# Order of the left-over and wide value products, and their waits, in the windowed attention's accumulation on the Tensor engine

A Trainium2 kernel in raw Bass, reviewed for correctness before it was run.

## The reference

~~~python
import numpy as np
import jax
import jax.numpy as jnp
def _softmax(x, axis=-1):
    return jax.nn.softmax(x, axis=axis)
def _gelu(x):
    return jax.nn.gelu(x, approximate=True)
def _silu(x):
    return jax.nn.silu(x)
def _sigmoid(x):
    return jax.nn.sigmoid(x)
def _layernorm(x, axis=-1, eps=1e-05):
    m = jnp.mean(x, axis=axis, keepdims=True)
    v = jnp.var(x, axis=axis, keepdims=True)
    return (x - m) / jnp.sqrt(v + eps)
def _scatter_add(tgt, idx, src, axis=0):
    return tgt.at[idx].add(src)
def _segment_sum(src, seg, n):
    return jax.ops.segment_sum(src, seg, n)
kernel_name = 'mk_flamingo_gated_d1_seqx_r4_2e12b6'
def setup_inputs(seed: int=0):
    np.random.seed(seed)
    _w = jnp.asarray
    def _rec_inputs():
        import jax
        import jax.numpy as jnp
        _rk = jax.random.key(seed)
        x = -0.0002928 + 1 * jax.random.normal(jax.random.fold_in(_rk, 1), (2, 512, 256), jnp.float32)
        _lenS = 512 - jax.random.randint(jax.random.fold_in(_rk, 7), (2,), 0, max(1, 512 // 4) + 1, jnp.int32)
        _lenS2 = 1024 - jax.random.randint(jax.random.fold_in(_rk, 8), (2,), 0, max(1, 1024 // 4) + 1, jnp.int32)
        _ctx_1024P = jax.random.normal(jax.random.fold_in(_rk, 11), (2, 16, 256), jnp.float32)
        _ctx_1024c = jax.random.dirichlet(jax.random.fold_in(_rk, 511), 0.3 * jnp.ones((16,), jnp.float32), (2, 1024))
        _ctx_1024t = jnp.einsum('bsk,bkd->bsd', _ctx_1024c, _ctx_1024P)
        _ctx_1024t = _ctx_1024t * jax.lax.rsqrt(jnp.mean(jnp.square(_ctx_1024t)) + 1e-12) * 0.953939
        ctx_1024 = -1.39393e-06 + 0.999914 * (_ctx_1024t + 0.3 * jax.random.normal(jax.random.fold_in(_rk, 611), (2, 1024, 256), jnp.float32))
        _validS = jnp.arange(512)[None, :] < _lenS[:, None]
        _validS2 = jnp.arange(1024)[None, :] < _lenS2[:, None]
        _causal = jnp.tril(jnp.ones((512, 512), dtype=bool))
        mask_BxSxS2_bk1 = jnp.broadcast_to(_validS2[:, None, :], (2, 512, 1024))
        _g = jax.random.normal(jax.random.fold_in(_rk, 9001), (2, 1), jnp.float32)
        _g = jnp.sign(_g) * jnp.maximum(jnp.abs(_g), 1.0) + (_g == 0) * 1.0
        g_xattn = _g[0]
        g_ffn = _g[1]
        return (x, ctx_1024, mask_BxSxS2_bk1, g_xattn, g_ffn)
    x, ctx_1024, mask_BxSxS2_bk1, g_xattn, g_ffn = _rec_inputs()
    def _L0_xattn_setup():
        import jax, jax.numpy as jnp
        import numpy as np
        DIM = 256
        HEADS = 16
        DIM_HEAD = 64
        INNER = HEADS * DIM_HEAD
        B, N = (2, 512)
        key = jax.random.key(seed)
        ks = jax.random.split(key, 8)
        q = jax.random.normal(ks[0], (B, N, DIM), dtype=jnp.float32)
        k = jax.random.normal(ks[1], (B, N, DIM), dtype=jnp.float32)
        v = jax.random.normal(ks[2], (B, N, DIM), dtype=jnp.float32)
        causal = jnp.triu(jnp.ones((N, N), dtype=jnp.bool_), k=1)
        mask = jnp.broadcast_to(causal, (B, N, N))
        s = 0.02
        Wq = jax.random.normal(ks[3], (DIM, INNER), dtype=jnp.float32) * s
        Wk = jax.random.normal(ks[4], (DIM, INNER), dtype=jnp.float32) * s
        Wv = jax.random.normal(ks[5], (DIM, INNER), dtype=jnp.float32) * s
        Wo = jax.random.normal(ks[6], (INNER, DIM), dtype=jnp.float32) * s
        bo = jnp.zeros((DIM,), dtype=jnp.float32)
        return {'q': q, 'k': k, 'v': v, 'mask': mask, 'Wq': Wq, 'Wk': Wk, 'Wv': Wv, 'Wo': Wo, 'bo': bo}
    _L0_xattn_all = _L0_xattn_setup()
    _L0_xattn_in = {k: v for k, v in _L0_xattn_all.items() if k in ('Wq', 'Wk', 'Wv', 'Wo', 'bo')}
    del _L0_xattn_all
    def _L0_ffn_setup():
        import jax, jax.numpy as jnp
        import numpy as np
        H = 256
        I = 256
        E = 8
        key = jax.random.key(seed)
        ks = jax.random.split(key, 8)
        s = 0.02
        x = jax.random.normal(ks[0], (4, 512, H), dtype=jnp.float32)
        Wg = jax.random.normal(ks[1], (H, E), dtype=jnp.float32) * s
        bg = jnp.zeros((E,), dtype=jnp.float32)
        W1 = jax.random.normal(ks[2], (E, H, I), dtype=jnp.float32) * s
        b1 = jnp.zeros((E, I), dtype=jnp.float32)
        W2 = jax.random.normal(ks[3], (E, I, H), dtype=jnp.float32) * s
        b2 = jnp.zeros((E, H), dtype=jnp.float32)
        return {'x': x, 'Wg': Wg, 'bg': bg, 'W1': W1, 'b1': b1, 'W2': W2, 'b2': b2}
    _L0_ffn_all = _L0_ffn_setup()
    _L0_ffn_in = {k: v for k, v in _L0_ffn_all.items() if k in ('Wg', 'bg', 'W1', 'b1', 'W2', 'b2')}
    del _L0_ffn_all
    return {'x': x, 'ctx_1024': ctx_1024, 'mask_BxSxS2_bk1': mask_BxSxS2_bk1, 'g_xattn': g_xattn, 'g_ffn': g_ffn, 'L0_xattn_Wq': _L0_xattn_in['Wq'], 'L0_xattn_Wk': _L0_xattn_in['Wk'], 'L0_xattn_Wv': _L0_xattn_in['Wv'], 'L0_xattn_Wo': _L0_xattn_in['Wo'], 'L0_xattn_bo': _L0_xattn_in['bo'], 'L0_ffn_Wg': _L0_ffn_in['Wg'], 'L0_ffn_bg': _L0_ffn_in['bg'], 'L0_ffn_W1': _L0_ffn_in['W1'], 'L0_ffn_b1': _L0_ffn_in['b1'], 'L0_ffn_W2': _L0_ffn_in['W2'], 'L0_ffn_b2': _L0_ffn_in['b2']}
def reference(x, ctx_1024, mask_BxSxS2_bk1, g_xattn, g_ffn, L0_xattn_Wq, L0_xattn_Wk, L0_xattn_Wv, L0_xattn_Wo, L0_xattn_bo, L0_ffn_Wg, L0_ffn_bg, L0_ffn_W1, L0_ffn_b1, L0_ffn_W2, L0_ffn_b2):
    import jax
    import jax.numpy as jnp
    def _L0_xattn_ref(q, k, v, mask, Wq, Wk, Wv, Wo, bo):
        import jax, jax.numpy as jnp
        import numpy as np
        DIM = 256
        HEADS = 16
        DIM_HEAD = 64
        INNER = HEADS * DIM_HEAD
        B, N = (2, 512)
        h, d = (HEADS, DIM_HEAD)
        scale = d ** (-0.5)
        b, n, _ = q.shape
        def heads_split(x):
            return x.reshape(b, -1, h, d).transpose(0, 2, 1, 3)
        qh = heads_split(q @ Wq)
        kh = heads_split(k @ Wk)
        vh = heads_split(v @ Wv)
        dots = jnp.einsum('bhid,bhjd->bhij', qh, kh) * scale
        mask_value = -jnp.finfo(dots.dtype).max
        dots = jnp.where(mask[:, None, :, :], mask_value, dots)
        attn = jax.nn.softmax(dots, axis=-1)
        out = jnp.einsum('bhij,bhjd->bhid', attn, vh)
        out = out.transpose(0, 2, 1, 3).reshape(b, n, h * d)
        out = out @ Wo + bo
        return out
    def _L0_ffn_ref(x, Wg, bg, W1, b1, W2, b2):
        import jax, jax.numpy as jnp
        import numpy as np
        H = 256
        I = 256
        E = 8
        B, S, Hd = x.shape
        xf = x.reshape(-1, Hd)
        logits = xf @ Wg + bg
        gates = jax.nn.softmax(logits, axis=-1)
        idx = jnp.argmax(gates, axis=-1)
        h = jax.nn.gelu(jnp.einsum('th,ehi->tei', xf, W1) + b1, approximate=False)
        y = jnp.einsum('tei,eih->teh', h, W2) + b2
        out = jnp.take_along_axis(y, idx[:, None, None], axis=1)[:, 0, :]
        return out.reshape(B, S, Hd)
    x = x + jnp.tanh(g_xattn[0]) * _L0_xattn_ref(_layernorm(x, axis=-1), ctx_1024, ctx_1024, mask_BxSxS2_bk1, L0_xattn_Wq, L0_xattn_Wk, L0_xattn_Wv, L0_xattn_Wo, L0_xattn_bo)
    x = x + jnp.tanh(g_ffn[0]) * _L0_ffn_ref(_layernorm(x, axis=-1), L0_ffn_Wg, L0_ffn_bg, L0_ffn_W1, L0_ffn_b1, L0_ffn_W2, L0_ffn_b2)
    return x
_drawn_inputs = setup_inputs
def setup_inputs(seed=0):
    import zlib
    import numpy as np
    out = dict(_drawn_inputs(seed))
    spreads = {'L0_xattn_bo': (0.0, 0.1),
     'L0_ffn_bg': (0.0, 0.1),
     'L0_ffn_b1': (0.0, 0.476),
     'L0_ffn_b2': (0.0, 0.1)}
    factors = {'L0_xattn_Wq': 7.689, 'L0_xattn_Wk': 7.007}
    for name, (base, spread) in spreads.items():
        noise = np.random.default_rng([zlib.crc32(name.encode()), seed]).standard_normal(out[name].shape)
        drawn = base * np.exp(spread * noise) if base else spread * noise
        out[name] = jnp.asarray(drawn.astype(out[name].dtype))
    for name, factor in factors.items():
        out[name] = (out[name] * factor).astype(out[name].dtype)
    return out
~~~

## The kernel before

This version failed with a data race:

~~~text
PsumBankConflict: PSUM bank conflict (core 0): PE WRITE(o_bank) and the earlier Activation READ(o_bank) both use PSUM bank 6, partitions 0-31, and nothing orders them: the earlier instruction is Activation instruction #49 and engine PE is only synchronized with Activation instructions through #44. Two engines may not access one 2048-byte PSUM bank within the same 32-partition quadrant at the same time, reads included and whether or not their bytes overlap (here partitions 0-127 on Activation and 0-63 on PE): the bank is one single-ported RAM per partition and the hardware does not arbitrate. On trn2 the NEFF runs to completion and NRT reports TRAINIUM_NC_ERROR_TYPE_PSUM_COLLISION (NRT_EXEC_COMPLETED_WITH_ERR, code 1004), a colliding read can return corrupted data and a colliding Activation or DVE write is mostly dropped; measured for every pairing of a PE write, an Activation read or write and a DVE read or write in one block, clean across quadrants and across banks. Order the two with a semaphore wait, or put them on different banks. (neuron-cc's scheduler fences such pairs, in a pass concourse does not run; Tile serializes the accesses to each PSUM bank.)
Prior Instruction I-1932 : ACT TensorCopy wait:S[ptrans_ready_first]>=2 out=[dt.float32@pT_set+1024:[[2048, 128], [64, 2], [128, 2], [1, 64]]] in=[dt.float32@o_bank_set+256:[[1024, 128], [512, 2], [1, 128]]]  update:S[pT_act_first]++1
[cut]
~~~

Parts that the change does not touch are left out, as marked.

~~~python
from contextlib import ExitStack
import math
import concourse.bass as bass
from concourse import mybir
ALU = mybir.AluOpType
ACT = mybir.ActivationFunctionType
AX = mybir.AxisListType
F32 = mybir.dt.float32
BF16 = mybir.dt.bfloat16
I32 = mybir.dt.int32
U8 = mybir.dt.uint8
U16 = mybir.dt.uint16
P = 128
EPS = 1e-5
class Visit:
    def __init__(self, sem, kind):
        self.s_ctx = sem(f"s_ctx_{kind}")
        self.ctxT_ps = sem(f"ctxT_ps_{kind}")
        self.ctxT_ready = sem(f"ctxT_ready_{kind}")
        self.k_ps = sem(f"k_ps_{kind}")
        self.k_act = sem(f"k_act_{kind}")
        self.k_dve = sem(f"k_dve_{kind}")
# ... lines 23 to 31 left out
        self.ptrans_ready = sem(f"ptrans_ready_{kind}")
        self.pT_act = sem(f"pT_act_{kind}")
        self.pT_dve = sem(f"pT_dve_{kind}")
        self.o_ready = sem(f"o_ready_{kind}")
        self.o_act = sem(f"o_act_{kind}")
# ... lines 37 to 65 left out
def flamingo_kernel(nc, x, ctx_in, mask, g_xattn, g_ffn, wq, wk, wv, wo, bo, wg, bg, w1, b1, w2, b2, out):
    B, N, D = x.shape
    S = ctx_in.shape[1]
    INNER = wq.shape[1]
    DH = 64
    H = INNER // DH
    E, _, I = w1.shape
    SCALE = DH ** -0.5
    BIG = 3.3e38
    LARGEST = 3.4e38
    DC = D // P
    IC = I // P
    QT = N // P
    TT = B * QT
    T = B * N
    CK = 256
    KT = CK // P
    NC = S // CK
    KB = 32
    NB = S // KB
    WB = 5
    WK = WB * KB
    M = INNER // P
    PER = 2 * M
    KU = M // 2
    VU = KT * INNER // 512
    AHEAD = 2
    PB = 4
    CH = T // P
    STEPS = CH - 2
    NV = 8
    RW = D + 4
    MEAN, VAR, RSTD, TOKEN = D, D + 1, D + 2, D + 3
    NOWHERE = T
    LEFT_E = P // QT
    sorted_rows = nc.dram_tensor("sorted_rows", [E * CH * P, RW], F32, kind="Internal").ap()
    with ExitStack() as stack:
        def sb(name, shape, dt=F32):
            return stack.enter_context(nc.sbuf_tensor(name, shape, dt))
        def sem(name):
            return stack.enter_context(nc.semaphore(name))
# ... lines 107 to 160 left out
        k_sb = sb("k_sb", [P, M, CK])
        v_sb = sb("v_sb", [P, KT, INNER])
        maskneg = sb("maskneg", [P, QT, CK], BF16)
        probs = sb("probs", [P, PB, 2, 2, CK])
# ... lines 165 to 184 left out
        ROUTED = ((0, QT), (QT, QT // 2), (QT + QT // 2, QT // 2))
# ... lines 186 to 204 left out
        s_bank = [stack.enter_context(nc.psum_tensor(f"s_bank{i}", [P, 2, 512], F32)) for i in range(2)]
        t_bank = stack.enter_context(nc.psum_tensor("t_bank", [P, 2, 512], F32))
        o_bank = stack.enter_context(nc.psum_tensor("o_bank", [P, 2, 512], F32))
        bank = [pair[:, i] for pair in (s_bank[0], s_bank[1], t_bank, o_bank) for i in range(2)]
        s_x = [None] + [sem(f"s_x{b}") for b in range(1, B)]
        s_x_tile = [sem(f"s_x_tile{q}") for q in range(QT)]
# ... lines 211 to 279 left out
        slot_ready = sem("slot_ready")
        head_rows = [slice(r * DH, (r + 1) * DH) for r in range(2)]
        def hT_bank(p):
            return bank[2 + p % 2]
        V_ORDER = (0, 2, 3, 1)
# ... lines 285 to 288 left out
        def v_dst(v):
            half = INNER // 512
            return v_sb[:, v // half, (v % half) * 512:(v % half + 1) * 512], bank[4 + v]
        WIDE = P
        LEFT = WK - WIDE
        JOBS = M
        HALF = N // 2
# ... lines 296 to 298 left out
        pT_flat = pT[:].rearrange("p a h k n -> p (a h k n)")
        wide_pT = pT_flat[:, 0:4 * HALF].rearrange("p (a h n) -> p a h n", a=2, h=2)
        left_pT = pT_flat[:, 4 * HALF:5 * HALF]
        wide_of_row_half = wide_pT.rearrange("p a h (i r n) -> p r (a h i) n", i=2, r=2)
        left_of_row_half = left_pT.rearrange("p (i r n) -> p r i n", i=2, r=2)
        left_probs = pT_flat[:, 5 * HALF:7 * HALF].rearrange("p (s i r) -> p s i r", s=PB // 2, i=2)
        window_probs = probs[:].rearrange("p s i h k -> p s (i h k)")[:, :, 0:6 * WIDE]
        def window_part(u, i, h):
            at = 3 * WIDE * i + WK * h
            return window_probs[:, u % PB, at:at + WK]
        def window_wide(u):
            return window_probs[:, u % PB, :].rearrange("p (n k) -> p n k", n=4)[:, :, 0:WIDE]
# ... lines 311 to 319 left out
        LAST = NB - WB
# ... lines 321 to 326 left out
        def window_v_dst(v):
            return v_sb[:, 0, v * 512:(v + 1) * 512], bank[(4, 6)[v]]
        v_left = v_sb[:, 1, 0:INNER // 2].rearrange("p (g h d) -> p g h d", h=2, d=DH)
        left_rows = [slice(s * LEFT, (s + 1) * LEFT) for s in range(4)]
        def o_dst(slot, u):
# ... lines 332 to 334 left out
        def _(sp):
# ... lines 336 to 446 left out
            with sp.If(sp.value_load(one_each[0:1, 0:1], min_val=0, max_val=1) > 0):
                rest(False)
            with sp.Else():
                rest(True)
        @block.gpsimd
        def _(pool):
# ... lines 453 to 462 left out
            nc.gpsimd.iota(tile_start[:], pattern=[[P, STEPS]], base=2 * P, channel_multiplier=0,
                           allow_small_or_imprecise_dtypes=True)
            nc.gpsimd.iota(chunk_row[:], pattern=[[CH * P, E]], base=0, channel_multiplier=0,
                           allow_small_or_imprecise_dtypes=True)
            nc.gpsimd.iota(tile_second[:], pattern=[[1, NV]], base=2, channel_multiplier=0,
                           allow_small_or_imprecise_dtypes=True)
            nc.gpsimd.iota(tile_no[:], pattern=[[1, NV]], base=0, channel_multiplier=0,
                           allow_small_or_imprecise_dtypes=True)
            nc.gpsimd.iota(block_no[:], pattern=[[1, NB]], base=0, channel_multiplier=0,
                           allow_small_or_imprecise_dtypes=True)
            nc.gpsimd.iota(block_left[:], pattern=[[1, NB]], base=-NB, channel_multiplier=0,
                           allow_small_or_imprecise_dtypes=True)
            nc.gpsimd.iota(e_before[:], pattern=[[-1, E], [1, E]], base=0, channel_multiplier=0,
                           allow_small_or_imprecise_dtypes=True)
            nc.gpsimd.memset(before[:], 1.0).then_inc(pool_step, 1)
            pool.wait_ge(pool_step, 2)
# ... lines 479 to 507 left out
            def put_out(g, p):
                pool.wait_ge(experts[g].y_taken, p + 1)
                nc.gpsimd.indirect_dma_start(out=out_rows, in_=srow[g][:, p, 0:D], in_offset=None,
                                             out_offset=bass.IndirectOffsetOnAxis(
                                                 ap=srow[g][:, p, TOKEN:RW].bitcast(I32), axis=0),
                                             bounds_check=last_row, oob_is_err=False).then_inc(s_out, 16)
            def normalise(S, g, keys, also):
                for u in range(PER):
# ... lines 516 to 521 left out
            def normalise_window(b, also):
                for u in range(PER):
# ... lines 524 to 526 left out
                    nc.gpsimd.tensor_tensor(window_wide(u), window_wide(u), r.rearrange("p i h -> p (i h)")
                                            .unsqueeze(2).broadcast_to([P, 4, WIDE]), ALU.mult).then_inc(first.pn_ready, 1)
                    nc.gpsimd.tensor_tensor(left_probs[:, job % 2, :, a * DH:(a + 1) * DH]
                                            .rearrange("p i (h k) -> p i h k", h=2), window_left(u),
                                            r.unsqueeze(3).broadcast_to([P, 2, 2, LEFT]), ALU.mult).then_inc(first.pn_ready, 1)
# ... lines 532 to 599 left out
            with pool.If(pool.value_load(one_each[0:1, 1:2], min_val=0, max_val=1) > 0):
                rest(True)
            with pool.Else():
                rest(False)
        @block.scalar
        def _(act):
# ... lines 606 to 654 left out
            def take_exp(S, g, u, sums, tiles=(0, 1)):
                m, j = u // 2, u % 2
                for i in tiles:
                    act.wait_ge(S.negm_ready, 4 * g + (4 * u + 2 * i + 2))
                    for h in range(2):
                        at = (slice(None), 2 * j + i, slice(2 * m + h, 2 * m + h + 1))
                        last = nc.scalar.activation(probs[:, u % PB, i, h, :], probs[:, u % PB, i, h, :], ACT.Exp,
                                                    bias=sums[0][at], scale=-1.0, accum_out=sums[1][at])
                if i == 1:
                    last.then_inc(S.probs_ready, 1)
            def take_pT(S, g, u):
                act.wait_ge(S.ptrans_ready, g * 2 + (2 * u + 1))
                if u >= 2:
                    act.wait_ge(S.o_ready, g + (u - 1))
                nc.scalar.copy(pT[:, u % 2, 0].rearrange("p t n -> p (t n)"), bank[4]).then_inc(S.pT_act, 1)
            def take_o(S, g, u, slot):
                act.wait_ge(S.o_ready, g + (u + 1))
# ... lines 672 to 679 left out
            def window_exp(b, u):
                m, j = unit_of(u)
                for i in range(2):
                    act.wait_ge(first.negm_ready, 4 * b * PER + (4 * u + 2 * i + 2))
                    for h in range(2):
                        at = (slice(None), 2 * j + i, slice(2 * m + h, 2 * m + h + 1))
                        last = nc.scalar.activation(window_part(u, i, h), window_part(u, i, h), ACT.Exp,
                                                    bias=negm_run[at], scale=-1.0, accum_out=l_run[at])
                last.then_inc(first.probs_ready, 1)
            def job_pT_left(b, job):
                act.wait_ge(first.ptrans_ready, 2 * (b * JOBS + job) + 2)
                if job >= 1:
                    act.wait_ge(first.o_ready, b * JOBS + job)
                nc.scalar.copy(left_of_row_half, o_bank[:, :, HALF:HALF + P].rearrange("p r (i n) -> p r i n", i=2))\
                    .then_inc(first.pT_act, 1)
            def attend_window(b, fill, also):
                if b > 0:
# ... lines 697 to 703 left out
                nc.scalar.copy(*window_v_dst(0)).then_inc(first.v_act, 1)
                for job in range(JOBS):
                    if job + 1 < JOBS:
                        for u in (2 * job + 2, 2 * job + 3):
                            window_exp(b, u)
# ... lines 709 to 766 left out
            def gelu(X, p, bias):
# ... lines 768 to 770 left out
                for ic in range(IC):
                    at = slice(ic * P, (ic + 1) * P)
                    last = nc.scalar.activation(hT[:, p % 2, at], hT_bank(p)[:, at], ACT.Gelu, bias=bias(ic))
                last.then_inc(X.hT_ready, 1)
            def expert_bias(e):
# ... lines 776 to 852 left out
            with act.If(one > 0):
                rest(False)
            with act.Else():
                rest(True)
        @block.vector
        def _(dve):
# ... lines 859 to 971 left out
            def route_logits(r):
                R = routes[r]
                at, tiles = ROUTED[r][0] % QT, ROUTED[r][1]
                shape = [P, tiles, E]
                if r == 0:
                    logits = bank[5][:, 2 * P:3 * P].rearrange("p (t e) -> p t e", e=LEFT_E)[:, :, 0:E]
                else:
                    logits = bank[5][:, at * E:(at + tiles) * E].rearrange("p (t e) -> p t e", e=E)
                dve.wait_ge(logit_ps, r + 2)
                then(nc.vector.tensor_reduce(R.lmax[:], logits, AX.X, ALU.max))
# ... lines 982 to 990 left out
            def route_earlier(r):
                R = routes[r]
# ... lines 993 to 996 left out
            def route_rank(r):
                R = routes[r]
# ... lines 999 to 1008 left out
            def route_place(r):
                R = routes[r]
# ... lines 1011 to 1055 left out
            def take_y(g, p):
                X = experts[g]
# ... lines 1058 to 1083 left out
            def take_pT(S, g, u):
                dve.wait_ge(S.ptrans_ready, g * 2 + (2 * u + 2))
                if u >= 2:
                    dve.wait_ge(S.o_ready, g + (u - 1))
                nc.vector.tensor_copy(pT[:, u % 2, 1].rearrange("p t n -> p (t n)"), bank[5]).then_inc(S.pT_dve, 1)
            def take_o(S, g, u, slot):
                dve.wait_ge(S.o_ready, g + (u + 1))
                nc.vector.tensor_copy(*o_dst(slot, u)).then_inc(S.o_dve, 1)
            def window_max(b, u, tiles=(0, 1)):
                m, j = unit_of(u)
                if tiles[0] == 0:
                    if u >= PB:
                        dve.wait_ge(first.ptrans_ready, 2 * (b * JOBS + (u - PB) // 2) + 2)
                    dve.wait_ge(first.scores_ready, b * PER + (u + 1))
                for i in tiles:
# ... lines 1099 to 1111 left out
            def job_pT_wide(b, job):
                dve.wait_ge(first.ptrans_ready, 2 * (b * JOBS + job) + 1)
                if job >= 1:
                    dve.wait_ge(first.o_ready, b * JOBS + job)
                nc.vector.tensor_copy(wide_of_row_half, t_bank[:].rearrange("p r (u n) -> p r u n", n=DH)).then_inc(first.pT_dve, 1)
            def job_o(b, job):
                quad, j = job // 2, job % 2
                dve.wait_ge(first.o_ready, b * JOBS + job + 1)
                nc.vector.tensor_copy(oT[:, b, 2 * quad:2 * quad + 2, j * HALF:(j + 1) * HALF],
                                      o_bank[:, :, 0:HALF]).then_inc(first.o_dve, 1)
            def take_left_v(b):
                dve.wait_ge(first.v_ps, b * 3 + 3)
                for h in range(2):
                    last = nc.vector.tensor_scalar(v_left[:, :, h, :], bank[7][:, 0:256].rearrange("p (g d) -> p g d", d=DH),
                                                   of_slot[:, h:h + 1], None, ALU.mult)
                last.then_inc(first.v_dve, 1)
            def attend_window(b, w, fill, also):
# ... lines 1129 to 1151 left out
                take_left_v(b)
                for job in range(JOBS):
                    if 1 <= job < JOBS - 1:
                        window_max(b, 2 * job + 2, (0,))
                    if job >= 1:
                        window_sum(b, 2 * job + 1)
                    if 1 <= job < JOBS - 1:
                        window_max(b, 2 * job + 2, (1,))
                        window_max(b, 2 * job + 3)
                    elif job == JOBS - 1:
                        fill(0)
                    if job >= 1:
                        job_o(b, job - 1)
                    if job + 1 < JOBS:
                        window_sum(b, 2 * job + 2)
                    job_pT_wide(b, job)
                    also(job)
                fill(1)
                job_o(b, JOBS - 1)
                fill(2)
                fill(3)
# ... lines 1173 to 1237 left out
            def later_visits(b):
                dve.reg_mov(left, dve.value_load(visit[0:1, b, 0:1], min_val=1, max_val=NC))
                dve.reg_add(left, left, -1)
                with dve.Fori(0, NC - 1) as i:
                    with dve.If(dve.snap(left) > 0):
# ... lines 1243 to 1262 left out
                        def widen(m):
                            for a, w in enumerate((w_old, w_new)):
                                last = nc.vector.tensor_copy(w_wide[:, m % 2, a], w[:, :, 2 * m:2 * m + 2]
                                                             .unsqueeze(3).broadcast_to([P, QT, 2, DH]))
                            last.then_inc(merge_w, 1)
                        widen(0)
# ... lines 1269 to 1356 left out
            with dve.If(one > 0):
                rest(False)
            steps[0], stds[0] = so_far
            with dve.Else():
                rest(True)
        @block.tensor
        def _(pe):
            pe.sem_inc(later.ctxT_ps, 1)
            def keep_busy(count):
                for _ in range(count):
                    nc.tensor.matmul(bank[0][:, 0:P], ones[:], ones[:], start=True, stop=True)
            pe.wait_ge(ident_ready, 2)
            keep_busy(7)
# ... lines 1370 to 1392 left out
            def visit_sums():
                pe.wait_ge(visit_part, B)
                nc.tensor.matmul(bank[6][0:1, 0:B * NB], ones[:, 0:1], visit_p[:].rearrange("p b c -> p (b c)"),
                                 start=True, stop=True).then_inc(visit_ps, 1)
            early_context()
            keep_busy(4)
# ... lines 1399 to 1426 left out
                for c in range(DC):
                    last = nc.tensor.transpose(xt2_bank(tt)[:, c * P:(c + 1) * P], xn2[:, tt, c * P:(c + 1) * P],
                                               ident[:])
                last.then_inc(xt2_ps, 1)
            LAST_ROUTED = tuple(at + tiles - 1 for at, tiles in ROUTED)
            def tile_logits(tt):
                pe.wait_ge(xt2_sb, tt + 1)
                at = slice((tt % QT) * E, (tt % QT + 1) * E)
                for first_tile, tiles in ROUTED:
                    if tt == first_tile:
                        q = tt % QT
                        nc.tensor.matmul(bank[5][:, q * E:(q + tiles) * E].rearrange("p (t e) -> p t e", e=E),
                                         ones[0:1, :], bg_sb[0:1, 0:E].unsqueeze(1).broadcast_to([1, tiles, E]),
                                         start=True, stop=False)
                for c in range(DC):
                    last = nc.tensor.matmul(bank[5][:, at], xnT[:, c, tt * P:(tt + 1) * P], wg_sb[:, c, 0:E], start=False,
                                            stop=(tt in LAST_ROUTED and c == DC - 1))
                if tt in LAST_ROUTED:
                    last.then_inc(logit_ps, 1)
            def batch_logits():
                pe.wait_ge(xt2_sb, QT)
                by_tile = [bank[5][t * LEFT_E:(t + 1) * LEFT_E, P:2 * P] for t in range(QT)]
                for t in range(QT):
                    nc.tensor.matmul(by_tile[t], bg_sb[0:1, :], ones[0:1, :], start=True, stop=False)
                for c in range(DC):
                    for t in range(QT):
                        last = nc.tensor.matmul(by_tile[t], wg_sb[:, c, :], xnT[:, c, t * P:(t + 1) * P], start=False,
                                                stop=(c == DC - 1))
                last.then_inc(logit_ps, 1)
            def batch_logits_back():
                pe.wait_ge(logitT_taken, 1)
                nc.tensor.transpose(bank[5][:, 2 * P:3 * P], logitT[:], ident[:]).then_inc(logit_ps, 1)
            def ranks(r):
                pe.wait_ge(route_const, 1)
                pe.wait_ge(count_ready, r + 1)
                nc.tensor.matmul(bank[5][:, 64:64 + E], before[:], routes[r].count[:], start=True, stop=True)
                nc.tensor.matmul(bank[5][:, 64 + E:64 + 2 * E], ones[:], routes[r].count[:], start=True, stop=True)\
                    .then_inc(rank_ps, 1)
            def project_q(b, m):
                if m >= 4:
                    pe.wait_ge(q_odd if m % 2 else q_even, b * KU + m // 2 - 1)
                elif b > 0:
                    pe.wait_ge(first.negm_ready, 4 * (b * PER - 1 + m // 2))
                if b == 0 and m == 1:
                    pe.wait_ge(early_k, KU)
                if b == 0 and m == M // 2:
                    pe.wait_ge(s_wq[1], 16)
                for c in range(DC):
                    if b == 0 and m == 4 and c == 1:
                        visit_sums()
                    if b == 0 and m == 0 and c == 1:
                        pe.wait_ge(pro_dve, 1)
                    last = nc.tensor.matmul(bank[m % 4], wq_sb[:, c, m * P:(m + 1) * P],
                                            xnT[:, c, b * N:(b + 1) * N], start=(c == 0), stop=(c == DC - 1))
                last.then_inc(q_ps, 1)
            def context(S, n, b):
                if S is first:
                    pe.wait_ge(s_first_ctx[b], 16)
                else:
                    pe.wait_ge(S.s_ctx, n * 16 + 16)
                pe.wait_ge(q_even, (b + 1) * KU - 1)
                for c in range(DC):
                    for t in range(KT):
                        last = nc.tensor.transpose(bank[0][:, c * CK + t * P:c * CK + (t + 1) * P],
                                                   ctx_sb[:, b, t, c * P:(c + 1) * P], ident[:])
                last.then_inc(S.ctxT_ps, 1)
            def window_context(b):
                pe.wait_ge(s_first_ctx[b], 32)
                pe.wait_ge(q_even, (b + 1) * KU - 1)
                for c in range(DC):
                    nc.tensor.transpose(bank[0][:, c * CK:c * CK + WIDE], ctx_sb[:, b, 0, c * P:(c + 1) * P], ident[:])
                    last = nc.tensor.transpose(bank[0][:, c * CK + WIDE:c * CK + WK], ctx_sb[0:LEFT, b, 1, c * P:(c + 1) * P],
                                               ident[0:LEFT, 0:LEFT])
                last.then_inc(first.ctxT_ps, 1)
            def attend_window(b, fill, also):
                g = b * PER
                def scores(u):
                    m, j = unit_of(u)
                    if u >= 2:
                        pe.wait_ge(first.negm_ready, 4 * g + 4 * (u - 1))
                    for i in range(2):
                        q = 2 * j + i
                        for h in range(2):
                            last = nc.tensor.matmul(s_bank[u % 2][:, h, i * CK:i * CK + WK],
                                                    q_sb[head_rows[h], b, m, q * P:(q + 1) * P],
                                                    k_sb[head_rows[h], m, 0:WK], start=True, stop=True)
                    last.then_inc(first.scores_ready, 1)
                def transposes(job):
                    if job >= 1:
                        pe.wait_ge(first.pT_dve, b * JOBS + job)
                        pe.wait_ge(first.pT_act, b * JOBS + job)
                    for a in range(2):
                        u = 2 * job + a
                        pe.wait_ge(first.pn_ready, 2 * (g + u) + 1)
                        for i in range(2):
                            for h in range(2):
                                at = (4 * a + 2 * h + i) * DH
                                for r in range(2):
                                    last = nc.tensor.transpose(bank[4 + r][:, at:at + DH],
                                                               window_wide(u)[head_rows[r], 2 * i + h, :],
                                                               ident[head_rows[r], head_rows[r]])
                    last.then_inc(first.ptrans_ready, 1)
                    if job >= 1:
                        pe.wait_ge(first.o_dve, b * JOBS + job)
                    else:
                        pe.wait_ge(first.v_dve, b * 2 + 2)
                    pe.wait_ge(first.pn_ready, 2 * (g + 2 * job + 2))
                    for i in range(2):
                        for r in range(2):
                            last = nc.tensor.transpose(o_bank[:, r, HALF + i * DH:HALF + (i + 1) * DH],
                                                       left_probs[head_rows[r], job % 2, i, :],
                                                       ident[head_rows[r], head_rows[r]])
                    last.then_inc(first.ptrans_ready, 1)
                def values(job):
                    quad = job // 2
                    pe.wait_ge(first.pT_dve, b * JOBS + (job + 1))
                    if job >= 1:
                        pe.wait_ge(first.o_dve, b * JOBS + job)
                    for a in range(2):
                        for h in range(2):
                            at = h * M + 2 * quad + a
                            nc.tensor.matmul(o_bank[head_rows[h], a, 0:HALF], v_sb[:, 0, at * DH:(at + 1) * DH],
                                             wide_pT[:, a, h, :], start=True, stop=False)
                    pe.wait_ge(first.pT_act, b * JOBS + (job + 1))
                    for a in range(2):
                        last = nc.tensor.matmul(o_bank[:, a, 0:HALF], v_sb[head_rows[a], 1, quad * P:(quad + 1) * P],
                                                left_pT[head_rows[a], :], start=False, stop=True)
                    last.then_inc(first.o_ready, 1)
                def project_v(v):
                    for c in range(DC):
                        if v < 2:
                            by_head = wv_sb[:, c, :].rearrange("p (m h d) -> p h m d", h=2, d=DH)
                            last = nc.tensor.matmul(window_v_dst(v)[1], ctxT[:, c, wide_keys[v]], by_head[:, v],
                                                    start=(c == 0), stop=(c == DC - 1))
                        else:
                            by_slot = wv_sb[:, c, :].rearrange("p (g s d) -> p s g d", s=4, d=DH)
                            for s in range(4):
                                last = nc.tensor.matmul(bank[7][left_rows[s], 0:256], ctxT[:, c, left_keys[s % 2]], by_slot[:, s],
                                                        start=(c == 0), stop=(c == DC - 1))
                    last.then_inc(first.v_ps, 1)
                pe.wait_ge(q_even, (b + 1) * KU)
                pe.wait_ge(q_odd, (b + 1) * KU)
                if b > 0:
                    pe.wait_ge(first.ctxT_ready, b)
                    for u in range(1, 1 + KU):
                        if u == KU:
                            pe.wait_ge(x2_ready, b * QT)
                        for i in range(2):
                            m = 2 * u - 2 + i
                            for c in range(DC):
                                last = nc.tensor.matmul(window_k_bank(u)[:, i * CK:i * CK + WK],
                                                        wk_sb[:, c, m * P:(m + 1) * P], ctxT[:, c, 0:WK],
                                                        start=(c == 0), stop=(c == DC - 1))
                        last.then_inc(first.k_ps, 1)
                        also(f"k{u}")
                    pe.wait_ge(first.k_act, (b - 1) * 2 + 2)
                    pe.wait_ge(first.k_dve, (b - 1) * 2 + 1)
                    scores(0)
                    scores(1)
                else:
                    scores(0)
                    scores(1)
                    pe.wait_ge(s_wv, 16)
                    pe.wait_ge(pro_act, 3)
                    pe.wait_ge(b1_ready, 1)
                project_v(0)
                also("v0")
                scores(2)
                project_v(1)
                also("v1")
                scores(3)
                if b > 0:
                    pe.wait_ge(first.k_dve, (b - 1) * 2 + 2)
                project_v(2)
                for job in range(JOBS):
                    if 1 <= job < JOBS - 1:
                        scores(2 * job + 2)
                        scores(2 * job + 3)
                    elif job == JOBS - 1:
                        fill(0)
                    if job == 0:
                        pe.wait_ge(first.v_act, b + 1)
                    else:
                        values(job - 1)
                    transposes(job)
                fill(1)
                values(JOBS - 1)
                fill(2)
                fill(3)
            def attend(S, n, b, fill, also):
                g = n * PER
                def scores(u):
                    m, j = u // 2, u % 2
                    if u >= 2:
                        pe.wait_ge(S.negm_ready, 4 * g + 4 * (u - 1))
                    for i in range(2):
                        q = 2 * j + i
                        for h in range(2):
                            last = nc.tensor.matmul(s_bank[u % 2][:, h, i * CK:(i + 1) * CK],
                                                    q_sb[head_rows[h], b, m, q * P:(q + 1) * P],
                                                    k_sb[head_rows[h], m, :], start=True, stop=True)
                    last.then_inc(S.scores_ready, 1)
                def transposes(u):
                    pe.wait_ge(S.pn_ready, g + (u + 1))
                    if u >= 1:
                        pe.wait_ge(S.pT_act, g + u)
                        pe.wait_ge(S.pT_dve, g + u)
                    for h in range(2):
                        for t in range(KT):
                            for i in range(2):
                                last = nc.tensor.transpose(bank[4 + h][:, t * CK + i * P:t * CK + (i + 1) * P],
                                                           probs[:, u % PB, i, h, t * P:(t + 1) * P], ident[:])
                        last.then_inc(S.ptrans_ready, 1)
                def values(u):
                    m = u // 2
                    pe.wait_ge(S.pT_act, g + (u + 1))
                    pe.wait_ge(S.pT_dve, g + (u + 1))
                    if u >= 2:
                        pe.wait_ge(S.o_dve if u % 2 else S.o_act, n * M + u // 2)
                    for t in range(KT):
                        for h in range(2):
                            last = nc.tensor.matmul(bank[6 + u % 2][h * DH:(h + 1) * DH, 0:CK],
                                                    v_sb[:, t, (2 * m + h) * DH:(2 * m + h + 1) * DH],
                                                    pT[:, u % 2, h, t, :], start=(t == 0), stop=(t == KT - 1))
                    last.then_inc(S.o_ready, 1)
                def project_v(v):
                    t, half = v // (INNER // 512), v % (INNER // 512)
                    for c in range(DC):
                        last = nc.tensor.matmul(bank[4 + v], ctxT[:, c, t * P:(t + 1) * P],
                                                wv_sb[:, c, half * 512:(half + 1) * 512],
                                                start=(c == 0), stop=(c == DC - 1))
                    last.then_inc(S.v_ps, 1)
                pe.wait_ge(q_even, (b + 1) * KU)
                pe.wait_ge(q_odd, (b + 1) * KU)
                pe.wait_ge(S.ctxT_ready, n + 1)
                for u in range(1, 1 + KU):
                    for i in range(2):
                        m = 2 * u - 2 + i
                        for c in range(DC):
                            last = nc.tensor.matmul(bank[u % 4][:, i * CK:(i + 1) * CK],
                                                    wk_sb[:, c, m * P:(m + 1) * P], ctxT[:, c, :],
                                                    start=(c == 0), stop=(c == DC - 1))
# ... lines 1669 to 1715 left out
            def before_projection(b, later_too):
# ... lines 1717 to 1720 left out
                else:
                    pe.wait_ge(first.o_dve, (b + 1) * M)
                pe.wait_ge(first.pT_act, (b + 1) * (PER if later_too else M))
                pe.wait_ge(first.pT_dve, (b + 1) * (PER if later_too else M))
            for m in range(M):
                project_q(0, m)
# ... lines 1727 to 1732 left out
            def chunk_transposes(g, p):
                X = experts[g]
# ... lines 1735 to 1740 left out
            def hidden(g, e):
                X = experts[g]
# ... lines 1743 to 1750 left out
            def result(g, p, weights):
                X = experts[g]
# ... lines 1753 to 1798 left out
            def rest(later_too):
# ... lines 1800 to 1870 left out
                with pe.If(pe.value_load(over_any[0:1, 0:1], min_val=0, max_val=1) > 0):
# ... lines 1872 to 1874 left out
                    for k in range(NV):
                        with pe.If(used > k):
                            X = experts[2]
# ... lines 1878 to 1899 left out
            with pe.If(one > 0):
                rest(False)
            with pe.Else():
                rest(True)
_INS = ['x', 'ctx_1024', 'mask_BxSxS2_bk1', 'g_xattn', 'g_ffn', 'L0_xattn_Wq', 'L0_xattn_Wk', 'L0_xattn_Wv',
        'L0_xattn_Wo', 'L0_xattn_bo', 'L0_ffn_Wg', 'L0_ffn_bg', 'L0_ffn_W1', 'L0_ffn_b1', 'L0_ffn_W2', 'L0_ffn_b2']
def kernel(**inputs):
# ... lines 1907 to 1909 left out
    from concourse.bass_utils import run_bass_kernel_spmd as _run
    nc = _bacc.Bacc("TRN2", target_bir_lowering=False, num_devices=1)
    arrays, args = {}, []
    for name in _INS:
        a = _np.ascontiguousarray(inputs[name])
        arrays[f"in_{name}_dram"] = a
        args.append(nc.dram_tensor(f"in_{name}_dram", a.shape, _mybir.dt.from_np(a.dtype), kind="ExternalInput").ap())
    shape = inputs['x'].shape
    args.append(nc.dram_tensor("out_0_dram", shape, _mybir.dt.float32, kind="ExternalOutput").ap())
# ... lines 1919 to 1922 left out
~~~

## The change

The windowed attention accumulates each job's output in `o_bank`. The upper columns of the same two banks hold the transposed left-over probabilities until the Scalar engine has copied them out. The change makes the Tensor engine wait for that copy before it first writes the banks. It opens the accumulation with the left-over product over all 128 partitions, then waits for the Vector engine's copy of the wide probabilities and adds the two per-head wide products on top.

~~~diff
--- before.py
+++ after.py
@@ -1538,20 +1538,20 @@
                                                        ident[head_rows[r], head_rows[r]])
                     last.then_inc(first.ptrans_ready, 1)
                 def values(job):
                     quad = job // 2
-                    pe.wait_ge(first.pT_dve, b * JOBS + (job + 1))
+                    pe.wait_ge(first.pT_act, b * JOBS + (job + 1))
                     if job >= 1:
                         pe.wait_ge(first.o_dve, b * JOBS + job)
                     for a in range(2):
+                        nc.tensor.matmul(o_bank[:, a, 0:HALF], v_sb[head_rows[a], 1, quad * P:(quad + 1) * P],
+                                         left_pT[head_rows[a], :], start=True, stop=False)
+                    pe.wait_ge(first.pT_dve, b * JOBS + (job + 1))
+                    for a in range(2):
                         for h in range(2):
                             at = h * M + 2 * quad + a
-                            nc.tensor.matmul(o_bank[head_rows[h], a, 0:HALF], v_sb[:, 0, at * DH:(at + 1) * DH],
-                                             wide_pT[:, a, h, :], start=True, stop=False)
-                    pe.wait_ge(first.pT_act, b * JOBS + (job + 1))
-                    for a in range(2):
-                        last = nc.tensor.matmul(o_bank[:, a, 0:HALF], v_sb[head_rows[a], 1, quad * P:(quad + 1) * P],
-                                                left_pT[head_rows[a], :], start=False, stop=True)
+                            last = nc.tensor.matmul(o_bank[head_rows[h], a, 0:HALF], v_sb[:, 0, at * DH:(at + 1) * DH],
+                                                    wide_pT[:, a, h, :], start=False, stop=True)
                     last.then_inc(first.o_ready, 1)
                 def project_v(v):
                     for c in range(DC):
                         if v < 2:
~~~

## The check

The check is the build for the chip, then a run in the instruction-level simulator with its race detector on. The run must end, and the outputs must be finite and agree with the reference within bounds. The ways it can end:

A. it passes
B. a data race: two accesses to the same memory (SBUF, PSUM or DRAM) that nothing orders, a PSUM bank conflict among them
C. a semaphore race: a wait that different increments can meet, or an increment or clear that is not ordered with a wait and can change what the wait sees
D. deadlock or hang: instructions wait on each other for ever, whether the build finds the cycle, the simulator stops, or the run times out
E. NaN or inf turns up in an output or on the way
F. wrong values: finite, but they differ from the reference by more than the check allows
G. a read of memory that was never written or still holds another tile's data, or an access out of bounds
H. the build refuses the kernel: no space, an operand or instruction that the hardware rules do not allow, or a check of the builder such as low-precision accumulation
I. the chip stops the program with an error

## The review, before the run

**The reported conflict.** The Scalar engine reads `o_bank[:, :, HALF:HALF + P]` in `job_pT_left` and increments `pT_act`. The old `values` wrote `o_bank` before it waited on `pT_act`. The new code waits `first.pT_act >= b * JOBS + (job + 1)` before any write. That value is reached only by the copy of this same job, because each job increments once and one engine does it. The conflict is closed for every job and both batches.

**Other users of banks 6 and 7.**
- `job_o(job-1)` reads on Vector. `values(job)` and the left transposes of `transposes(job)` both wait `o_dve >= b * JOBS + job`.
- Scalar's read of job `j` follows `ptrans_ready` 2j+2. The Tensor engine raises that after its `o_dve` wait, so it cannot meet `job_o(j-1)`.
- `job_o(j)` waits `o_ready` j+1, which follows the `pT_act` wait, so it cannot meet Scalar's read of job `j`.
- For job 0, `take_left_v` and the bank 6 value copy come before `v_dve` b*2+2, which `transposes(0)` awaits.
- After job 7, `before_projection` waits `o_dve >= (b+1)*M`. M = JOBS = 8, so the count fits.

**Written-bits.** The PSUM page of the Trainium skill says that a starting matmul clears the bits of the whole bank over the quadrants it writes. The left product writes partitions 0-127, columns 0-255, of bank 6+a with `start=True`. It sets the bits in all four quadrants. The wide products for h=0 (partitions 0-63) and h=1 (64-127) then use `start=False` on the same columns, so each adds. The two values of `a` use different banks, so neither clears the other. The clear also covers columns 256-383, whose data has already been copied out.

**Shapes and layout.**
- The left stationary operand is `v_sb[head_rows[a], 1, quad * P:(quad + 1) * P]`: 64 rows, 128 columns as (h, d).
- `of_slot` is applied per h in `take_left_v`. If it is the slot indicator its name suggests, the block is zero outside slot 2a+h, so one matmul serves both heads.
- Its moving operand, 64 rows by 256 queries, starts at the same partition.
- The head index 4*quad + 2a + h agrees between `by_slot` and `at = h * M + 2 * quad + a`.
- Query order (i, r, n) agrees in `left_of_row_half` and `wide_of_row_half`.
- The 64-row products for a=0 and a=1 go to different banks, so no two row tiles share a bank.

**Reuse of SBUF.** Both copies into `pT` wait `o_ready >= b * JOBS + job`, so `values(job-1)` has finished reading. For job 0 of batch 1, `ptrans_ready` of that batch follows the previous `values(7)` in Tensor order. `left_probs` alternates on job%2. Its rewrite follows `window_max`, which awaits the transposes two jobs back.

**Deadlock.** Both waits were already inside `values`, with no increment between them, so swapping them adds no cycle. In loop trip `job`, `values(job-1)` needs Scalar's and Vector's copies from trip job-1. Scalar's exponentials for 2*job and 2*job+1 come before its copy and need scores issued in Tensor trip job-1 (before the loop for job 1). Vector's `job_o(job-1)` comes after the maxima, whose scores the Tensor engine issues earlier in the same trip. The chain advances.

**Semaphores.** `pT_act`, `pT_dve`, `o_ready` and `o_dve` each have one incrementing engine on this path, and all waits are monotone.

**Numerics and initialisation.** Only the order of an fp32 sum changes. All 128 rows of `v_left` and `left_pT` are written: four 32-row slots into bank 7, and both `a` halves of `left_probs`.

**Least trusted.** The earlier run stopped at job 0 of batch 0. Jobs 1-7, the `fill` and `also` pieces, and the routing use of `bank[5]` beside batch 1's `t_bank` transposes have therefore not been exercised in this version, and many of those lines are not shown. A second conflict there is the main risk. A smaller one is a group check that dislikes a full-height start closed by two half-height stops. `tile_logits` already closes a wide start with narrower matmuls, so that looks tolerated.

A 0.70, B 0.13, C 0.02, D 0.04, E 0.01, F 0.06, G 0.02, H 0.015, I 0.005

Forecast: A

## The result

The version passed the check. It also gave the right result on a Trainium2 chip.

## Why

**The earlier try names the hole.** The version before stopped with a PE write and an Activation read both on bank 6. The instruction it prints is a Scalar copy from `o_bank` that waits `ptrans_ready_first` >= 2 and increments `pT_act_first`. In `job_pT_left` that wait is `2 * (b * JOBS + job) + 2`, so this is batch 0, job 0. The PE write covers partitions 0-63, which is the shape of a wide product with h = 0.

The read covers columns 256-383 of banks 6 and 7. The old `values` began writing columns 0-255 of the same banks without waiting for Scalar's copy of that job, and a bank conflict does not depend on the bytes overlapping.

**What now orders the two.** The first wait in `values` is `pe.wait_ge(first.pT_act, b * JOBS + (job + 1))`. Job 0 of batch 0 needs 1, and the last job of batch 1 needs 16. Each `job_pT_left` adds one, on one engine, so the value is reached only when this job's copy has completed. The one wait covers both banks. Waiting for `b * JOBS + job` instead would admit the previous job's copy and leave the conflict open (not run).

**The accumulation flags had to move with the order.** The left product writes `o_bank[:, a, 0:HALF]` on all 128 partitions and now carries `start=True, stop=False`. The two wide products cover partitions 0-63 and 64-127 of the same columns with `start=False, stop=True`, so each adds.

Had the wide products kept `start=True`, each would have overwritten the left sum in its own half. Had the left product kept `start=False`, it would have met whatever bits the columns held. Neither was run. The index `a` picks a different bank, so the second left product does not clear the first one's bits.

**What the left product reads early.** It now runs before the `pT_dve` wait. Its moving operand `left_pT` is written by Scalar alone, and Vector writes the separate columns of `wide_pT`. Its stationary operand is `v_left`, written by Vector in `take_left_v`. That is covered by `pe.wait_ge(first.v_dve, b * 2 + 2)` in `transposes(0)`, which the Tensor engine passes before `values(0)`. The wide products still wait for `pT_dve` before they read `wide_pT`.

**The other reader of the banks.** `job_o` reads `o_bank[:, :, 0:HALF]` on Vector. The line `pe.wait_ge(first.o_dve, b * JOBS + job)` still stands before the first matmul for jobs 1 to 7. Had it been left beside the wide products, the left product could have met `job_o(job - 1)` as far as that line goes. `transposes(job)` waits for the same value earlier, so that slip would have been harmless here (not run).

**No cycle.** `transposes(job)` raises `ptrans_ready` to 2*job + 2 within its batch before `values(job)` waits on Scalar. Scalar's copy waits for that and for `o_ready` of `values(job - 1)`. Both come earlier in Tensor order. Scalar's earlier work is in its way too, but the old `values` held the same waits with no increment between them, so the swap adds no cycle.

**What is not settled.** No run separates moving the wait from reordering the products. By the code, moving the wait alone would also have closed the reported conflict. The result as printed also does not show which branches under `If` were taken.

## On a chip

A simulator pass leaves open what written-bits the banks hold when the kernel starts on a chip, since the PSUM page of the Trainium skill says they persist from earlier kernels. By the code, the full-height `start=True` makes the sums in `o_bank` independent of that state. The chip run gave the right result.

## The review in hindsight

The forecast was right. Two steps decided it. The first was matching `pT_act >= b * JOBS + (job + 1)` to one increment per job, which closes the conflict the earlier run reported. The second was checking that the full-height `start=True` sets the bits under both half-height wide products, so that "each adds".

The review kept 0.13 for a second conflict in code the earlier run had not reached. That was a fair reserve, because the earlier run had stopped at job 0 of batch 0. The passing run found no such conflict.

One step was thin. The review cleared the swap of the two waits for deadlock, but it did not say which ordering the left product lost when it moved ahead of the `pT_dve` wait. Its stationary operand `v_left` comes from Vector. The line that still covers it is the `v_dve` wait in `transposes(0)`. The review quotes that wait only for banks 6 and 7.

## What to carry to other kernels

When a PSUM bank holds two things at once in the same 32-partition quadrants, an accumulation in some columns and scratch for another engine in others, the writes of the accumulation and the other engine's read of the scratch must be ordered, even though the columns differ; here the first write of the accumulation waits for the read. When the order of products in a group changes, move the start and stop flags with it, and check that the starting product covers every partition and column that later products add to. When a product moves ahead of a wait, list its operands again and find for each the wait that still covers it.
